# A change to a kernel

A Trainium2 kernel in raw Bass. Each change is traced through the code before it is run; then its result is given, and at the end why.

## The inputs

From the reference program:

~~~python
kernel_name = 'mk_perceiver_d1_seqx_r8_60ffd0'
~~~

The reference program's inputs, by name, type and shape:

~~~text
x: float32 [1, 128, 512]
ctx_4096: float32 [1, 2048, 512]
L0_xattn_Wq: float32 [1536, 512]
L0_xattn_Wk: float32 [384, 512]
L0_xattn_Wv: float32 [384, 512]
L0_xattn_Wo: float32 [512, 1536]
L0_attn_W_in: float32 [2048, 512]
L0_attn_conv_w: float32 [1024, 4]
L0_attn_conv_b: float32 [1024]
L0_attn_Wx: float32 [64, 1024]
L0_attn_dt_ln_w: float32 [32]
L0_attn_b_ln_w: float32 [16]
L0_attn_c_ln_w: float32 [16]
L0_attn_Wdt: float32 [1024, 32]
L0_attn_dt_bias: float32 [1024]
L0_attn_A: float32 [1024, 16]
L0_attn_D_param: float32 [1024]
L0_attn_W_out: float32 [512, 1024]
L0_ffn_gate_w: int32 [512, 1792]
L0_ffn_gate_z: int32 [4, 1792]
L0_ffn_gate_s: float32 [4, 1792]
L0_ffn_up_w: int32 [512, 1792]
L0_ffn_up_z: int32 [4, 1792]
L0_ffn_up_s: float32 [4, 1792]
L0_ffn_down_w: int32 [1792, 512]
L0_ffn_down_z: int32 [14, 512]
L0_ffn_down_s: float32 [14, 512]
~~~

## The kernel

This version passes the check below. Parts that the changes do not touch are left out, as marked.

~~~python
from contextlib import ExitStack
import concourse.bass as bass
from concourse import mybir
F32 = mybir.dt.float32
F32R = mybir.dt.float32r
I32 = mybir.dt.int32
ALU = mybir.AluOpType
ACT = mybir.ActivationFunctionType
AX_X = mybir.AxisListType.X
P = 128
T = 128
D = 512
KD = D // P
CTX = 2048
S = CTX + T
KV, G, HD = 4, 4, 96
HK = HD + 1
VW = HD + 2
CH = 256
NCH = 1 + CTX // CH
KT = S // P
NT = KV * KT
LAG = 4
NP = LAG + 1
# ... lines 25 to 30 stand in the diff
IT = I // P
GI = 4
ZC = 448
LATE = 8
FIRST = 8
CONV = ((0, 1), (2, 3), (4, 5), (6,), (7,))
SOFT = ((0, 2), (2, 4), (4, 8))
DT_B_C = ((0, R), (R, R + N), (R + N, R + 2 * N))
# ... lines 39 to 43 left out
def build(nc, A, out):
    with ExitStack() as ctx:
# ... lines 46 to 50 left out
        def at(offset, name, shape, dt=F32):
            with ExitStack() as hold:
                if offset:
                    count[0] += 1
                    hold.enter_context(nc.sbuf_tensor(f"skip{count[0]}", [P, offset // 4], F32))
                return hold.enter_context(nc.sbuf_tensor(name, shape, dt))
        class Row:
            def __init__(self, start):
                self.at = start
            def put(self, name, shape, dt=F32):
# ... lines 61 to 63 left out
                t = at(self.at, name, shape, dt)
                self.at += (n + 31) // 32 * 32
                return t
        fixed = Row(0)
        x_res = fixed.put("x_res", [P, D])
        x_n = fixed.put("x_n", [P, D])
        ident = fixed.put("ident", [P, P])
# ... lines 71 to 75 left out
        stats = fixed.put("stats", [P, 8])
        norm = fixed.put("norm", [P, 8])
# ... lines 78 to 88 left out
        kl_at = keys.at
        KL = keys.put("KL", [HK, KV, S], F32R)
        vh_at = keys.at
        VH = keys.put("VH", [P, KV, KT, VW], F32R)
        vl_at = keys.at
        VL = keys.put("VL", [P, KV, KT, VW], F32R)
        q_at = keys.at
        QH = keys.put("QH", [HK, KV, G * T], F32R)
        QL = keys.put("QL", [HK, KV, G * T], F32R)
        r_at = keys.at
        proj = Row(r_at)
# ... lines 100 to 104 left out
        att = Row(r_at)
        att.at += 3 * G * T * 4
# ... lines 107 to 109 left out
        rows_at = att.at
        w_gate3 = att.put("w_gate3", [P, I])
        w_up3 = att.put("w_up3", [P, I])
        o_raw_at = att.at
        o_raw = att.put("o_raw", [HK, G * T])
        ZB = D * 4
        homes = [at(r_at, "rows_a", [P, 2, D], I32), at(zs, "rows_b", [P, 2, D], I32),
                 at(q_at, "rows_c", [P, 2, KV * G * T], I32), at(q_at + ZB, "rows_d", [P, 2, KV * G * T], I32)]
        homes += [at(vl_at + 2 * ZB * i, f"rows_late{i}", [P, 2, D], I32) for i in range(LATE - 2)]
        w_gate = at(k_at, "w_gate", [P, KD - 1, I])
        w_up = at(kl_at, "w_up", [P, KD - 1, I])
        last_row = (KD - 1) * I * 4
        tail = KD * I * 4
        w_x = at(k_at + tail, "w_x", [P, DT, R + 2 * N])
        w_dt = at(k_at + tail + 2048, "w_dt", [R + 1, DI])
        w_dn = at(vh_at, "w_dn", [P, IT - 1, D])
        w_dnx = at(kl_at + tail, "w_dnx", [P, 1, D])
        w_inu = at(vl_at + ZB, "w_inu", [P, KD, DI])
        w_ing = [at(r_at + 2048 + 8192 * half, f"w_ing{half}", [P, KD, DI // 2]) for half in range(2)]
        mam = Row(r_at + 2048)
        B_b = mam.put("B_b", [P, N, T])
        C_b = mam.put("C_b", [P, N, T])
        mid = mam.at
        dA0 = mam.put("dA0", [P, N, T])
        mam.at += N * T * 4
        u_c = mam.put("u_c", [P, DT, T])
        w_out = [at(k_at + last_row, "w_out0", [P, 3, D]), at(kl_at + last_row, "w_out1", [P, 3, D]),
                 mam.put("w_out2", [P, DT - 6, D])]
        assert mam.at <= rows_at
        delta = at(q_at + 4096, "delta", [P, DT, T])
        sig = at(mid + 8192, "sig", [P, DT, T])
        d_diag = at(kl_at + tail + D * 4, "d_diag", [P, DT, P])
        dBu = [at(o, f"dBu{i}", [P, N, T]) for i, o in enumerate((vl_at, vl_at + 8192, q_at + 10240))]
        du = at(vl_at + 16384, "du", [P, DT, T])
        g_s = at(vl_at + 20480, "g_s", [P, DT, T])
        x_T = x_n[:, :].rearrange("p (k t) -> p k t", k=KD)
        small = Row(vl_at + 24576)
        sp = small.put("sp", [P, R + 2 * N])
        sq = small.put("sq", [P, R + 2 * N])
        dt_t = small.put("dt_t", [R + 1, T])
        y2 = [at(q_at + 2048 + 512 * i, f"y2{i}", [P, T]) for i in range(2)]
        ffn = Row(r_at)
# ... lines 152 to 154 left out
        assert ffn.at <= rows_at
        pairs = [pair(f"bank{i}") for i in range(4)]
        banks = [pairs[i // 2][:, i % 2 * 512:(i % 2 + 1) * 512] for i in range(8)]
        aux = [[banks[4], banks[5]], [banks[6], banks[7]]]
        scores = [banks[0], banks[1], banks[3]]
        names = (
            "x_in wk_in wv_in wo_in0 wo_in1 wout_in winu_in wing_in wing_late wx_in par_in ctx_in0 ctx_in1 wq_in0 wq_in1 "
            "zs_in0 zs_in1 zs_in2 zs_in3 zs_in4 zs_in5 zs_in6 zs_in7 zs_in8 zs_in9 wgate_in wup_in wdn_in out_done "
            "consts pads stat_ok rstd_ok xn_ok wk_split wv_split ctx_split wraw_free wq_free raw_free "
            "kv_filled kv_high kv_free aux_filled0 aux_filled1 aux_free0 aux_free1 q_high xT_copy wk_high "
# ... lines 165 to 171 stand in the diff
        aux_filled = [q["aux_filled0"], q["aux_filled1"]]
        aux_free = [q["aux_free0"], q["aux_free1"]]
        aux_items = []
# ... lines 175 to 185 left out
        mid = {(NCH - 1, 1): pre[NCH - 1], (NCH - 1, 2): [("mx", 0, NCH - 1)]}
        pre[NCH - 1] = [("nm", 0), ("mx", 1, 0)]
        for step in range(NT + LAG):
            todo = []
            h, t = step // KT, step % KT
# ... lines 191 to 194 left out
            if h >= 1 and t == LAG + 1:
                todo.append(("sm", h - 1))
            if h >= 1 and t in (LAG + 4, LAG + 7):
                todo.append(("pr", h - 1, int(t == LAG + 7)))
            step_extra[step] = todo
        add_aux(("xT",))
        for j in range(NCH):
            for it in mid.get((j, 1), []) + mid.get((j, 2), []) + pre[j]:
                add_aux(it)
        for step in range(NT + LAG):
# ... lines 205 to 207 left out
        for half in range(2):
            add_aux(("pr", KV - 1, half))
# ... lines 210 to 213 left out
        def projected(h):
            pair, k = aux_of(("pr", h, 1))
            return aux_filled[pair], k + 1
# ... lines 217 to 250 left out
            return q["pl_ok"], s + 1
        def u_bank(i):
            return banks[(0, 0, 1, 1, 6, 6, 7, 5)[i]]
# ... lines 254 to 259 stand in the diff
            if i == 0:
                return dA0[:, part * N // 2:(part + 1) * N // 2, :]
            return pairs[2 * part][:, :].rearrange("p (n t) -> p n t", n=N // 2)
        block = ctx.enter_context(nc.Block())
        @block.sync
        def _(sp_q):
            def load(dst, src, s):
                sp_q.dma_start(dst, src).then_inc(q[s], 16)
            load(x_res[:], A["x"], "x_in")
            load(w_raw[0][:], A["wk"], "wk_in")
            load(c_raw[0][:], A["ctx"][:, :, 0:CH], "ctx_in0")
            load(w_raw[1][:], A["wv"], "wv_in")
            load(c_raw[1][:], A["ctx"][:, :, CH:2 * CH], "ctx_in1")
            nq = 0
            for j in range(1, NCH):
                if nq < KV:
                    if nq < 2:
                        sp_q.wait_ge(q["wraw_free"], nq + 1)
                        sp_q.wait_ge(q["kv_filled"], 2 + nq)
                    else:
                        sp_q.wait_ge(q["wq_free"], nq - 1)
                    load(w_raw[nq % 2][:], A["wq"][:, :, nq * G * HD:(nq + 1) * G * HD], f"wq_in{nq % 2}")
                    nq += 1
                if j + 2 < NCH:
                    sp_q.wait_ge(q["raw_free"], j)
                    load(c_raw[(j + 1) % 2][:], A["ctx"][:, :, (j + 1) * CH:(j + 2) * CH], f"ctx_in{(j + 1) % 2}")
            load(conv_w[:], A["conv_w"], "par_in")
            load(conv_b[:], A["conv_b"], "par_in")
            load(a_par[:], A["a"], "par_in")
            load(d_par[:], A["d"], "par_in")
            load(ln_b[:, 0:R], A["ln_dt"].to_broadcast([P, R]), "par_in")
            load(ln_b[:, R:R + N], A["ln_b"].to_broadcast([P, N]), "par_in")
            load(ln_b[:, R + N:R + 2 * N], A["ln_c"].to_broadcast([P, N]), "par_in")
            sp_q.wait_ge(q["kv_filled"], kv_items_upto(NCH - 1))
            unit = 0
            def load_unit():
                nonlocal unit
                former = before_in_slot(unit)
                if former is not None:
                    sp_q.wait_ge(*scaled(former))
                kind, g, c = units[unit]
                n = D if kind == "down" else ZC
                for dst, src in ((zeros_at(unit), A[kind + "_z"]), (scales_at(unit), A[kind + "_s"])):
                    load(dst[:, 0:n], src[g:g + 1, c * n:(c + 1) * n].to_broadcast([P, n]), f"zs_in{slots[unit]}")
                unit += 1
            load(w_gate3[:].bitcast(I32), A["gate_w"][:, KD - 1, :], "wgate_in")
            load_unit()
            load_unit()
            load(w_up3[:].bitcast(I32), A["up_w"][:, KD - 1, :], "wup_in")
            while unit < FIRST:
                load_unit()
            load(WO[0][:], A["wo"][:, 0:G, :], "wo_in0")
            load(WO[1][:], A["wo"][:, G:2 * G, :], "wo_in1")
            for h in range(KV):
                sp_q.wait_ge(q["head_done"], h + 1)
                if h < KD - 1:
                    load(w_gate[:, h, :].bitcast(I32), A["gate_w"][:, h, :], "wgate_in")
                    for _ in range(3):
                        load_unit()
                    load(w_up[:, h, :].bitcast(I32), A["up_w"][:, h, :], "wup_in")
                if h == KV - 1:
                    sp_q.wait_ge(q["wing_in"], 16)
                    sp_q.wait_ge(q["wing_late"], 16)
                    sp_q.wait_ge(q["wx_in"], 48)
                    for m in range(2):
                        load(w_out[m][:], A["w_out"][:, 3 * m:3 * m + 3, :], "wout_in")
                lo, hi = down_tiles(h)
                load(w_dn[:, lo:min(hi, IT - 1), :].bitcast(I32), A["down_w"][:, lo:min(hi, IT - 1), :], "wdn_in")
                if hi == IT:
                    load(w_dnx[:].bitcast(I32), A["down_w"][:, IT - 1:IT, :], "wdn_in")
                while unit < by_pool and owner[unit] == h:
                    load_unit()
                if h + 2 < KV:
                    sp_q.wait_ge(*projected(h))
                    load(WO[h % 2][:], A["wo"][:, (h + 2) * G:(h + 3) * G, :], f"wo_in{h % 2}")
            sp_q.wait_ge(*projected(KV - 1))
            load(w_out[2][:], A["w_out"][:, 6:DT, :], "wout_in")
            load_unit()
            load_unit()
            sp_q.wait_ge(q["y_filled"], DT)
            sp_q.wait_ge(q["y2_ok"], DT)
            while unit < len(units):
                load_unit()
            sp_q.wait_ge(q["fin_ok"], 1)
            sp_q.dma_start(out, y_out[:]).then_inc(q["out_done"], 16)
            sp_q.wait_ge(q["out_done"], 16)
        @block.gpsimd
        def _(pool):
            pool.memset(ident[:], 0.0).then_inc(q["zero_ok"], 1)
# ... lines 349 to 352 left out
            pool.wait_ge(q["zero_ok"], 1)
            pool.affine_select(out=ident[:], in_=ident[:], compare_op=ALU.not_equal, fill=1.0, base=0,
# ... lines 355 to 357 left out
            for j in range(1, NCH):
                b = (j - 1) % 2
                pool.wait_ge(q[f"ctx_in{b}"], 16 * ((j - 1) // 2 + 1))
                if j >= 2:
                    pool.wait_ge(q["kv_filled"], kv_items_upto(j - 2))
                    pool.tensor_scalar(HH[j % 2][:], c_raw[b][:], 1.0, None, ALU.mult).then_inc(q["ctx_split"], 1)
# ... lines 364 to 373 left out
            def dequantise(u):
# ... lines 375 to 381 left out
                pool.wait_ge(q["deq_int"], u + 1)
                pool.tensor_copy(w, w.bitcast(I32)).then_inc(q["deq_cast"], 1)
                pool.wait_ge(q["deq_cast"], u + 1)
# ... lines 385 to 401 stand in the diff
                act.activation(dst, src, ACT.Ln, bias=e, scale=scale).then_inc(q["act_seq"], 1)
                seq[0] += 1
                act.wait_ge(q["act_seq"], seq[0])
                return act.activation(dst, dst, ACT.Exp, scale=-0.5)
            seq = [0]
            def chain(ins):
                ins.then_inc(q["act_seq"], 1)
                seq[0] += 1
                act.wait_ge(q["act_seq"], seq[0])
            def take_nT(k):
                act.wait_ge(q["nT_filled"], 2 * k)
                act.activation(x_T[:, 0:KD // 2, :], banks[4][:, 0:2 * T].rearrange("p (k t) -> p k t", k=2),
                               ACT.Copy).then_inc(q["nT_act"], 1)
# ... lines 415 to 417 left out
            rstd(stats[:, 7:8], norm[:, 0:1], eps[:, 0:1]).then_inc(q["rstd_ok"], 1)
            def evac_aux(item):
                pair, k = aux_of(item)
                act.wait_ge(aux_filled[pair], k + 1)
                src = aux[pair][0]
                if item[0] == "xT":
                    v = src[:, :].rearrange("p (k t) -> p k t", k=KD)
                    act.activation(x_nT[:], v, ACT.Copy).then_inc(q["xT_copy"], 1)
                    act.wait_ge(q["xT_copy"], 1)
                    act.sem_inc(aux_free[pair], 1)
                elif item[0] == "q":
                    for dst, v in query_moves(QH, src, item[1]):
                        last = act.activation(dst, v, ACT.Copy)
                    last.then_inc(q["q_high"], 1)
                elif item[0] == "nm":
                    act.activation(QH[HD:HK, item[1], :], src[HD:HK, :], ACT.Copy).then_inc(aux_free[pair], 1)
            evac_aux(("xT",))
            act.wait_ge(q["wk_in"], 16)
            for half in range(2):
                k = slice(KD // 2 * half, KD // 2 * (half + 1))
                act.activation(WKH[:, k, :], w_raw[0][:, k, :], ACT.Copy).then_inc(q["wk_high"], 1)
            act.wait_ge(q["ctx_in0"], 16)
            act.activation(HH[1][:], c_raw[0][:], ACT.Copy).then_inc(q["ctx_split"], 1)
            n = 0
            for j in range(NCH):
                lo, hi = chunk_cols(j)
                for part in range(kv_parts(j)):
                    act.wait_ge(q["kv_filled"], n + 1)
                    src = banks[n % 4]
                    if part < 2:
                        for dst, v in key_moves(KH, src, part, lo, hi):
                            last = act.activation(dst, v, ACT.Copy)
                        last.then_inc(q["kv_high"], 1)
                    else:
                        v = src[:, 0:KV * HD].rearrange("p (h d) -> p h d", h=KV)
                        act.activation(VH[:, :, lo // P + part - 2, 0:HD], v, ACT.Copy).then_inc(q["kv_high"], 1)
# ... lines 454 to 457 left out
            for s in range(NT + LAG):
                h, t = s // KT, s % KT
                if s < NT:
# ... lines 461 to 463 left out
                    if s >= NP:
                        act.wait_ge(q["pv_ok"], s - LAG)
                    act.activation(PH[s % NP][:], scores[s % 3][:, :], ACT.Exp, scale=SCALE)
                    act.activation(scores[s % 3][:, :], scores[s % 3][:, :], ACT.Exp, scale=SCALE).then_inc(q["exp_ok"], 1)
                if s >= LAG and (s - LAG) % KT == KT - 1:
                    hd = (s - LAG) // KT
                    act.wait_ge(q["head_done"], hd + 1)
                    if hd >= 1:
                        act.wait_ge(*projected(hd - 1))
                    act.activation(o_raw[:], banks[2][0:HK, :], ACT.Copy).then_inc(q["o_raw_ok"], 1)
                    if hd == KV - 2:
                        act.dma_start(w_inu[:], A["w_in"][:, :, 0:DI]).then_inc(q["winu_in"], 16)
                    elif hd == KV - 1:
                        act.wait_ge(*scaled(max(u for u in range(len(units)) if slots[u] == 0)))
                        for dst, src, done in ((w_ing[0][:], A["w_in"][:, :, DI:DI * 3 // 2], "wing_in"),
                                               (w_x[:], A["w_x"], "wx_in"),
                                               (w_dt[0:R, :], A["w_dt"], "wx_in"), (w_dt[R:R + 1, :], A["dt_bias"], "wx_in"),
                                               (w_ing[1][:], A["w_in"][:, :, DI * 3 // 2:2 * DI], "wing_late")):
                            act.dma_start(dst, src).then_inc(q[done], 16)
                for item in step_extra[s]:
                    if item[0] == "nm":
                        evac_aux(item)
            act.wait_ge(q["par_in"], 16 * 7)
            act.activation(conv_w[:], conv_w[:], ACT.Copy, scale=0.5)
            act.activation(conv_b[:], conv_b[:], ACT.Copy, scale=0.5).then_inc(q["conv_half"], 1)
            for i in range(DT):
                last = act.activation(d_diag[:, i, :], ident[:], ACT.Copy, scale=d_par[:, i:i + 1])
            last.then_inc(q["diag_ok"], 1)
            act.wait_ge(q["stat_ok"], 2)
            rstd(stats[:, 7:8], norm[:, 0:1], eps[:, 0:1]).then_inc(q["rstd_ok"], 1)
            take_nT(1)
            def sigmoid(dst, src):
                chain(act.activation(dst, src, ACT.Exp, scale=-1.0))
                chain(act.activation(dst, dst, ACT.Ln, bias=1.0))
# ... lines 498 to 500 left out
            for p in range(len(CONV) + 1):
# ... lines 502 to 507 left out
                if p >= 1:
                    sl = slice(CONV[p - 1][0], CONV[p - 1][-1] + 1)
                    act.wait_ge(q["conv_ok"], sl.stop)
                    act.activation(sig[:, sl, :], u_c[:, sl, :], ACT.Tanh).then_inc(q["sil_a"], 1)
            act.preload_act_table_set("natural_log_exp_and_others")
            def gate_sigmoid(half):
                act.wait_ge(q["g_filled"], half + 1)
                sigmoid(g_s[:, 4 * half:4 * half + 4, :],
                        banks[2 + half][:, :].rearrange("p (i t) -> p i t", i=4)).then_inc(q["gsil_a"], 1)
            act.wait_ge(q["ssm_filled"], 1)
            for a, (lo, hi) in enumerate(DT_B_C):
                last = act.activation(sq[:, lo:hi], banks[4][:, lo:hi], ACT.Square, scale=(hi - lo) ** -0.5,
                                      accum_out=norm[:, 2 + a:3 + a])
            chain(last)
            chain(act.activation(norm[:, 2:5], norm[:, 2:5], ACT.Ln, bias=eps[:, 1:2]))
            act.activation(norm[:, 2:5], norm[:, 2:5], ACT.Exp, scale=-0.5).then_inc(q["rms_ok"], 1)
            act.wait_ge(q["tr_filled"], 1)
# ... lines 525 to 534 stand in the diff
                act.wait_ge(q["bb_filled"], k + 1)
                dst, src = bcast(k)
                act.activation(dst, src, ACT.Copy).then_inc(q["bb_act"], 1)
            softplus_tail(0)
            def decays(i, part):
                if i >= 2:
                    act.wait_ge(q["scan_ok"], 2 * (i - 1) + part + 1)
                for m in range(part * N // 2, (part + 1) * N // 2):
                    last = act.activation(decay(i, part)[:, m % (N // 2), 1:T], delta[:, i, 1:T], ACT.Exp,
                                          scale=a_par[:, i, m:m + 1])
                last.then_inc(q["dA_ok"], 1)
# ... lines 546 to 576 stand in the diff
                if m >= 2:
                    act.wait_ge(q["h_part"], m - 1)
                act.activation(f_sig[m % 2][:, 0:n], banks[2 * (m % 2)][:, 0:n], ACT.Tanh, scale=0.5).then_inc(q["fs_a"], 1)
        @block.vector
        def _(dve):
            seq = [0]
            def chain(ins):
                ins.then_inc(q["dve_seq"], 1)
# ... lines 585 to 597 stand in the diff
                dve.tensor_copy(x_T[:, KD // 2:, :], banks[5][:, 0:2 * T].rearrange("p (k t) -> p k t",
                                                                                    k=2)).then_inc(q["nT_dve"], 1)
            dve.wait_ge(q["x_in"], 16)
            norm_rows(0)
            dve.wait_ge(q["consts"], 1)
            dve.tensor_copy(ident_r[:], ident[:]).then_inc(q["ident_ok"], 1)
            def wk_low(half):
                k = slice(KD // 2 * half, KD // 2 * (half + 1))
                dve.wait_ge(q["wk_high"], half + 1)
# ... lines 607 to 613 left out
            chain(dve.tensor_copy(WVH[:], w_raw[1][:]))
            chain(dve.tensor_tensor(WVL[:], w_raw[1][:], WVH[:].bitcast(F32), ALU.subtract))
            dve.sem_inc(q["wv_split"], 1)
            dve.sem_inc(q["wraw_free"], 1)
            def take_aux(item):
# ... lines 619 to 625 left out
                elif item[0] == "pr":
                    for m, bk in enumerate((a, b)):
                        if item[1] == KV - 1 and m == 0:
                            dve.wait_ge(q["tail_ok"], item[2] + 1)
                        elif item[1] == KV - 1:
                            dve.wait_ge(aux_filled[pair], k + 1)
                        dve.scalar_tensor_tensor(x_res[:], bk[:, :], r_sum[:, 2 * item[2] + m:2 * item[2] + m + 1],
                                                 x_res[:], ALU.mult, ALU.add).then_inc(q["x_acc"], 1)
# ... lines 634 to 641 left out
                elif item[0] == "mx":
                    _, h, j = item
                    lo, hi = chunk_cols(j)
# ... lines 645 to 655 left out
            def gate(half):
                sl = slice(4 * half, 4 * half + 4)
                dve.wait_ge(q["gsil_a"], half + 1)
                dve.tensor_tensor(g_s[:, sl, :], g_s[:, sl, :], banks[2 + half][:, :].rearrange("p (i t) -> p i t", i=4),
                                  ALU.mult).then_inc(q["gs_ok"], 1)
            def take_bcast(k):
                dve.wait_ge(q["bb_filled"], k + 1)
                dst, src = bcast(k)
                dve.tensor_copy(dst, src).then_inc(q["bb_dve"], 1)
            def zero_unit():
# ... lines 666 to 672 left out
                if scaled_by_dve(unit):
                    dve.wait_ge(q["deq_sub"], unit + 1 - by_pool)
                    dve.tensor_tensor(w, w, scales_at(unit)[:, 0:n], ALU.mult).then_inc(q["deq_dve"], 1)
                unit += 1
            n = 0
            for j in range(NCH):
                lo, hi = chunk_cols(j)
                for part in range(kv_parts(j)):
                    dve.wait_ge(q["kv_high"], n + 1)
                    src = banks[n % 4]
# ... lines 683 to 697 left out
            for s in range(NT + LAG):
# ... lines 699 to 702 left out
                if s < NT:
                    dve.wait_ge(q["exp_ok"], s + 1)
                    if s >= NP:
                        dve.wait_ge(q["pv_ok"], s - LAG)
# ... lines 707 to 714 left out
            dve.memset(dA0[:, :, 0:1], 0.0).then_inc(q["zero_ok"], 1)
            for p in range(len(CONV) + 1):
                if p < len(CONV):
                    dve.wait_ge(q["conv_a"], p + 1)
                    former = seq[0]
                    for shift in range(1, TAPS):
                        for i in CONV[p]:
# ... lines 722 to 724 left out
                            src = u_bank(i)
                            tap = dve.scalar_tensor_tensor(
                                u_c[:, i, shift:T], src[:, (i % 2) * T:(i % 2 + 1) * T - shift],
                                conv_w[:, i, TAPS - 1 - shift:TAPS - shift], u_c[:, i, shift:T], ALU.mult, ALU.add)
# ... lines 729 to 733 left out
                if p >= 1:
                    sl = slice(CONV[p - 1][0], CONV[p - 1][-1] + 1)
                    dve.wait_ge(q["sil_a"], p)
                    dve.scalar_tensor_tensor(u_c[:, sl, :], sig[:, sl, :], 1.0, u_c[:, sl, :],
                                             ALU.add, ALU.mult).then_inc(q["u_ok"], 1)
            dve.wait_ge(q["rms_ok"], 1)
            for a, (lo, hi) in enumerate(DT_B_C):
                dve.scalar_tensor_tensor(sp[:, lo:hi], banks[4][:, lo:hi], norm[:, 2 + a:3 + a], ln_b[:, lo:hi],
# ... lines 742 to 751 stand in the diff
            def grow(i, half):
# ... lines 753 to 764 stand in the diff
                    dve.wait_ge(q["y2_used"], i - 1)
                dve.tensor_tensor(y2[i % 2][:], banks[6 + i % 2][:, 0:T], g_s[:, i, :], ALU.mult).then_inc(q["y2_ok"], 1)
            def scan(i, part):
                n = slice(part * N // 2, (part + 1) * N // 2)
                flat = dBu[i % 3][:, n, :].rearrange("p n t -> p (n t)")
# ... lines 770 to 796 stand in the diff
                    softplus(2)
                if i in (2, 3):
                    gate(i - 2)
# ... lines 800 to 814 stand in the diff
            zero_unit()
            for m in range(ffn_groups()):
                n = min(GI, IT - GI * m) * T
                dve.wait_ge(q["fs_a"], m + 1)
                hs = h_T[:, GI * m:GI * m + n // T, :].rearrange("p i t -> p (i t)")
                chain(dve.scalar_tensor_tensor(f_sig[m % 2][:, 0:n], f_sig[m % 2][:, 0:n], 1.0, banks[2 * (m % 2)][:, 0:n],
                                               ALU.add, ALU.mult))
                for _ in range(2 if m < ffn_groups() - 1 else 0):
                    zero_unit()
                dve.wait_ge(q["up_filled"], m + 1)
# ... lines 825 to 830 stand in the diff
            def mm3(dst, wh, wl, xh, xl, start, stop):
                pe.matmul(dst, wh, xh, start=start, stop=False)
                pe.matmul(dst, wh, xl, start=False, stop=False)
                return pe.matmul(dst, wl, xh, start=False, stop=stop)
            def hold_clock(n):
                for _ in range(n):
                    pe.matmul(banks[0][:, 0:P], ident[:], ident[:], start=True, stop=True)
            def start_aux(item):
# ... lines 839 to 842 left out
                if item[0] == "xT":
                    pe.wait_ge(q["consts"], 1)
                    for k4 in range(KD):
                        pe.wait_ge(q["xn_ok"], 1 + k4 // 2)
                        last = pe.transpose(a[:, k4 * T:(k4 + 1) * T], x_n[:, k4 * P:(k4 + 1) * P], ident[:])
                elif item[0] == "q":
# ... lines 849 to 855 left out
                elif item[0] == "mx":
                    _, h, j = item
                    lo, hi = chunk_cols(j)
# ... lines 859 to 861 left out
                    for g in range(G):
                        bk = (a, b)[g // 2]
                        w = hi - lo
                        last = pe.matmul(bk[:, (g % 2) * w:(g % 2 + 1) * w], QH[0:HD, h, g * T:(g + 1) * T],
                                         KH[0:HD, h, lo:hi], start=True, stop=True)
                elif item[0] == "nm":
# ... lines 868 to 879 left out
                elif item[0] == "pr":
                    _, h, half = item
# ... lines 882 to 895 left out
            for j in range(NCH):
                lo, hi = chunk_cols(j)
# ... lines 898 to 940 left out
            for s in range(NT + LAG):
# ... lines 942 to 953 left out
                v = s - LAG
                if 0 <= v < NT:
                    hd, t = v // KT, v % KT
# ... lines 957 to 959 left out
                    last = mm3(banks[2][0:HK, :], VH[:, hd, t, 0:HK], VL[:, hd, t, 0:HK],
                               PH[v % NP][:], PL[v % NP][:], t == 0, t == KT - 1)
                    last.then_inc(q["pv_ok"], 1)
                    if t == KT - 1:
# ... lines 964 to 970 left out
            def transposes(k):
                for k4 in range(KD):
                    pe.wait_ge(q["xn_ok"], 2 * k + 1 + k4 // 2)
                    last = pe.transpose(banks[4 + k4 // 2][:, k4 % 2 * T:(k4 % 2 + 1) * T],
                                        x_n[:, k4 * P:(k4 + 1) * P], ident[:])
# ... lines 976 to 981 left out
            for i in range(DT):
# ... lines 983 to 985 left out
                    last = pe.matmul(u_bank(i)[:, (i % 2) * T:(i % 2 + 1) * T], w_inu[:, k4, i * P:(i + 1) * P],
                                     x_T[:, k4, :], start=(k4 == 0), stop=(k4 == KD - 1))
                if any(i == piece[-1] for piece in CONV):
                    last.then_inc(q["u_filled"], 1)
            pe.wait_ge(q["wing_in"], 16)
            def gate_tile(i):
                w = w_ing[i // 4][:, :, i % 4 * P:(i % 4 + 1) * P]
                for k4 in range(KD):
                    last = pe.matmul(banks[2 + i // 4][:, (i % 4) * T:(i % 4 + 1) * T], w[:, k4, :],
                                     x_T[:, k4, :], start=(k4 == 0), stop=(k4 == KD - 1))
                if i % 4 == 3:
                    last.then_inc(q["g_filled"], 1)
            def x_product(p):
                pe.wait_ge(q["u_ok"], p + 1)
                for m in CONV[p]:
                    last = pe.matmul(banks[4][:, 0:R + 2 * N], u_c[:, m, :], w_x[:, m, :],
                                     start=(m == 0), stop=(m == DT - 1))
                if p == len(CONV) - 1:
                    last.then_inc(q["ssm_filled"], 1)
            gate_tile(0)
            pe.wait_ge(q["wx_in"], 48)
            x_product(0)
            x_product(1)
            gate_tile(1)
            for p in range(2, len(CONV)):
                x_product(p)
            gate_tile(2)
            pe.wait_ge(q["spn_ok"], 1)
# ... lines 1014 to 1049 stand in the diff
                if i < 2:
                    pe.wait_ge(q["delta_ok"], 2 + i)
                else:
                    pe.wait_ge(q["y2_ok"], i - 1)
# ... lines 1054 to 1063 stand in the diff
                if i >= 1:
                    mamba_out(i - 1)
            mamba_out(DT - 1)
            def down(m):
                for i in range(GI * m, min(GI * m + GI, IT)):
# ... lines 1069 to 1072 left out
                    mm = pe.matmul(banks[5][:, :], h_T[:, i, :], w, start=first, stop=last)
                if m == ffn_groups() - 1:
                    mm.then_inc(q["down_filled"], 1)
# ... lines 1076 to 1081 stand in the diff
                    pe.wait_ge(*scaled(units.index((kind, KD - 2, (min(GI * m + GI, IT) * P - 1) // ZC))))
                    for c in range(min(GI, IT - GI * m)):
                        i = GI * m + c
                        for k4 in range(KD):
                            if m == side == c == 0:
                                half_ready(2, k4)
                            last = pe.matmul(banks[2 * (m % 2) + side][:, c * T:(c + 1) * T],
# ... lines 1089 to 1099 left out
def key_moves(dst, src, part, lo, hi):
    w = hi - lo
    if part == 0:
        moves = [(dst[0:HD, 0:2, lo:hi], src[0:HD, 0:2 * w].rearrange("p (h t) -> p h t", h=2))]
    else:
        moves = [(dst[0:HD, 2, lo:hi], src[0:HD, 0:w])]
    third = HD // (KV - 1)
    for m in range(2 - part):
        tile = 2 * part + m
        moves.append((dst[tile * third:(tile + 1) * third, KV - 1, lo:hi], src[HD:P, m * w:(m + 1) * w]))
    return moves
def query_moves(dst, src, h):
# ... lines 1112 to 1130 left out
def down_tiles(h):
    lo = (h * KT * VW) // D
    hi = ((h + 1) * KT * VW) // D
    return lo, (IT if h == KV - 1 else hi)
def units_of(h):
    u = [(k, h, c) for k in ("gate", "up") for c in range(I // ZC) if h < KD - 1]
    lo, hi = down_tiles(h)
# ... lines 1138 to 1142 left out
    def rows(a, parts=P):
# ... lines 1144 to 1185 left out
~~~

## The check

Each version is built for the chip and then run in the instruction-level simulator with its race detector on. The run must end, and the outputs must be finite and agree with the reference within bounds. A version can fail by a data race, a semaphore race, a deadlock, NaN or inf, wrong values, a read of memory that it has not written, or a refusal by the build. The simulator fills memory that was never written with NaN and refuses most reads of bytes that still belong to an earlier tile. The race detector takes semaphore waits and drains, with what follows from them, as order. Queue order serves between TensorE's matmuls and transposes, except in the row-tile case below; on another engine it does not order a compute instruction's write after an earlier compute instruction's read, whatever the distance. It also counts as data races, when nothing orders them, two engines on one PSUM bank and 32-partition quadrant, reads included; two matmuls from different row tiles of one tiling mode into one bank and quadrant; and two Pool instructions in which different Q7 cores both read or both write the same 16 partitions, the cores being counted from each operand's start partition. A wait on an engine's compute instruction covers its earlier compute instructions. Most reads of SBUF or PSUM bytes last written under another tensor's name are refused, padding included.

## Change 1, to the kernel above

~~~diff
--- before.py
+++ after.py
@@ -25,6 +25,7 @@
 DI = 1024
 DT = DI // P
 N = 16
+CP = 12
 R = 32
 TAPS = 4
 I = 1792
@@ -165,7 +166,7 @@
             "q_ok max_ok negmax_ok s_filled exp_ok pl_ok pv_ok head_done o_raw_ok x_acc ident_ok tail_ok conv_half "
             "deq_int deq_cast deq_sub deq_pool deq_dve nT_filled nT_act nT_dve u_filled g_filled conv_a conv_ok sil_a u_ok gsil_a gs_ok "
             "ssm_filled rms_ok spn_ok tr_filled dt_ok dt_one diag_ok delta_filled dl_a delta_ok du_ok "
-            "bb_filled bb_act bb_dve zero_ok dA_ok dBu_dve dBu_pool scan_ok yc_ok yc_pool y_filled y2_ok y2_used x2_ok "
+            "bb_filled bb_act bb_dve zero_ok dA_ok dBu_dve dBu_pool scan_ok yc_ok yc_pool y_filled x_new y2_ok y2_used x2_ok "
             "gate_filled up_filled fs_a h_part down_filled fin_ok act_seq dve_seq"
         ).split()
         q = {n: sem(n) for n in names}
@@ -254,6 +255,9 @@
         def bcast(k):
             return ((B_b if k < 4 else C_b)[:, 4 * (k % 4):4 * (k % 4) + 4, :],
                     banks[(0, 1, 4, 5)[k % 4]][:, :].rearrange("p (i t) -> p i t", i=4))
+        def z_of(k):
+            bank, col = ((5, 0), (6, 2 * T), (7, 0))[k]
+            return banks[bank][:, col:col + (SOFT[k][1] - SOFT[k][0]) * T].rearrange("p (i t) -> p i t", t=T)
         def parts_before(i):
             return i + (i > 0)
         def decay(i, part):
@@ -385,17 +389,25 @@
                 pool.tensor_tensor(w, w, scales_at(u)[:, 0:n], ALU.mult).then_inc(q["deq_pool"], 1)
             for u in range(by_pool):
                 dequantise(u)
-            for i in range(2, DT):
-                pool.wait_ge(q["yc_ok"], parts_before(i - 1))
-                pool.wait_ge(q["du_ok"], 2 if i < 4 else 3)
-                if i >= 3:
-                    pool.wait_ge(q["y_filled"], i - 2)
+            def outer(i):
+                pool.wait_ge(q["du_ok"], 1 if i < 2 else 2 if i < 4 else 3)
                 pool.tensor_tensor(dBu[i % 3][:], B_b[:], du[:, i:i + 1, :].to_broadcast([P, N, T]),
                                    ALU.mult).then_inc(q["dBu_pool"], 1)
-            pool.wait_ge(q["scan_ok"], 2 * (DT - 1))
-            half = slice(N // 2, N)
-            pool.tensor_tensor(dBu[(DT - 2) % 3][:, half, :], dBu[(DT - 2) % 3][:, half, :], C_b[:, half, :],
-                               ALU.mult).then_inc(q["yc_pool"], 1)
+            def share_of_c(i, lo, hi, scans):
+                n = slice(lo, hi)
+                pool.wait_ge(q["scan_ok"], 2 * i + scans)
+                pool.tensor_tensor(dBu[i % 3][:, n, :], dBu[i % 3][:, n, :], C_b[:, n, :],
+                                   ALU.mult).then_inc(q["yc_pool"], 1)
+            pool.wait_ge(q["bb_dve"], 3)
+            pool.wait_ge(q["bb_act"], 1)
+            outer(1)
+            outer(2)
+            for i in range(1, DT - 2):
+                share_of_c(i, CP, N, 2)
+                pool.wait_ge(q["y_filled"], i)
+                outer(i + 2)
+            share_of_c(DT - 2, N // 2, N, 2)
+            share_of_c(DT - 1, N // 4, N // 2, 1)
         @block.scalar
         def _(act):
             def rstd(src, dst, e, scale=1.0):
@@ -525,10 +537,8 @@
             act.activation(dt_t[0:R, :], banks[5][0:R, 0:T], ACT.Copy).then_inc(q["dt_ok"], 1)
             def softplus_tail(k):
                 sl = slice(*SOFT[k])
-                half = sl.start // 4
-                act.wait_ge(q["delta_filled"], half + 1)
-                z = banks[6 + half][:, (sl.start - 4 * half) * T:(sl.stop - 4 * half) * T]
-                chain(act.activation(sig[:, sl, :], z.rearrange("p (i t) -> p i t", t=T), ACT.Abs))
+                act.wait_ge(q["delta_filled"], k + 1)
+                chain(act.activation(sig[:, sl, :], z_of(k), ACT.Abs))
                 chain(act.activation(sig[:, sl, :], sig[:, sl, :], ACT.Exp, scale=-1.0))
                 act.activation(sig[:, sl, :], sig[:, sl, :], ACT.Ln, bias=1.0).then_inc(q["dl_a"], 1)
             def take_bcast(k):
@@ -546,31 +556,31 @@
             act.wait_ge(q["zero_ok"], 2)
             act.wait_ge(q["delta_ok"], 1)
             decays(0, 0)
-            take_bcast(2)
             take_bcast(3)
             decays(0, 1)
+            softplus_tail(1)
             for k in range(4, 8):
                 take_bcast(k)
-            act.wait_ge(q["bb_act"], 6)
-            act.wait_ge(q["bb_dve"], 2)
+            act.wait_ge(q["bb_act"], 5)
+            act.wait_ge(q["bb_dve"], 3)
             for part in range(2):
                 act.activation(decay(1, part)[:, :, 0:1], dA0[:, 0:N // 2, 0:1], ACT.Copy)
-            softplus_tail(1)
             decays(1, 0)
             decays(1, 1)
             softplus_tail(2)
-            gate_sigmoid(0)
             for i in range(2, DT):
                 if i in (2, 4):
                     act.wait_ge(q["delta_ok"], i // 2 + 1)
                 decays(i, 0)
                 decays(i, 1)
-                if i == 2:
-                    gate_sigmoid(1)
+                if i < 4:
+                    gate_sigmoid(i - 2)
             act.wait_ge(q["stat_ok"], 3)
             rstd(stats[:, 7:8], norm[:, 0:1], eps[:, 0:1]).then_inc(q["rstd_ok"], 1)
             act.preload_act_table_set("exp_and_others")
             take_nT(2)
+            act.wait_ge(q["xn_ok"], 6)
+            act.activation(x_res[:], banks[2][:, :], ACT.Copy).then_inc(q["x_new"], 1)
             for m in range(ffn_groups()):
                 n = min(GI, IT - GI * m) * T
                 act.wait_ge(q["gate_filled"], m + 1)
@@ -585,13 +595,14 @@
                 seq[0] += 1
                 dve.wait_ge(q["dve_seq"], seq[0])
             def norm_rows(k):
-                chain(dve.bn_stats(stats[:, 0:6], x_res[:]))
+                x = x_res[:, :] if k < 2 else banks[2][:, :]
+                chain(dve.bn_stats(stats[:, 0:6], x))
                 dve.bn_aggr(stats[:, 6:8], stats[:, 0:6]).then_inc(q["stat_ok"], 1)
                 dve.wait_ge(q["stat_ok"], k + 1)
                 dve.wait_ge(q["rstd_ok"], k + 1)
                 for half in range(2):
                     c = slice(half * D // 2, (half + 1) * D // 2)
-                    dve.tensor_scalar(x_n[:, c], x_res[:, c], stats[:, 6:7], norm[:, 0:1],
+                    dve.tensor_scalar(x_n[:, c], x[:, c], stats[:, 6:7], norm[:, 0:1],
                                       ALU.subtract, ALU.mult).then_inc(q["xn_ok"], 1)
             def take_nT(k):
                 dve.wait_ge(q["nT_filled"], 2 * k)
@@ -742,10 +753,8 @@
                                          ALU.mult, ALU.mult).then_inc(q["spn_ok"], 1)
             def softplus(k):
                 sl = slice(*SOFT[k])
-                half = sl.start // 4
                 dve.wait_ge(q["dl_a"], k + 1)
-                z = banks[6 + half][:, (sl.start - 4 * half) * T:(sl.stop - 4 * half) * T]
-                dve.scalar_tensor_tensor(delta[:, sl, :], z.rearrange("p (i t) -> p i t", t=T), 0.0, sig[:, sl, :],
+                dve.scalar_tensor_tensor(delta[:, sl, :], z_of(k), 0.0, sig[:, sl, :],
                                          ALU.max, ALU.add).then_inc(q["delta_ok"], 1)
                 dve.wait_ge(q["delta_ok"], k + 1)
                 dve.tensor_tensor(du[:, sl, :], delta[:, sl, :], u_c[:, sl, :], ALU.mult).then_inc(q["du_ok"], 1)
@@ -753,12 +762,13 @@
                 n = slice(half * N // 2, (half + 1) * N // 2)
                 dve.tensor_tensor(dBu[i][:, n, :], B_b[:, n, :], du[:, i:i + 1, :].to_broadcast([P, N // 2, T]),
                                   ALU.mult).then_inc(q["dBu_dve"], 1)
+            take_bcast(0)
             softplus(0)
-            take_bcast(0)
             take_bcast(1)
             dve.wait_ge(q["bb_dve"], 2)
             dve.wait_ge(q["du_ok"], 1)
             grow(0, 0)
+            take_bcast(2)
             def gate_out(i):
                 dve.wait_ge(q["y_filled"], i + 1)
                 if i >= 2:
@@ -770,27 +780,24 @@
                 dve.wait_ge(q["dA_ok"], 2 * i + part + 1)
                 dve.tensor_tensor_scan(flat, decay(i, part).rearrange("p n t -> p (n t)"), flat, 0.0,
                                        ALU.mult, ALU.add).then_inc(q["scan_ok"], 1)
-            def times_c(i, part, parts):
-                n = slice(part * N // parts, (part + 1) * N // parts)
-                dve.wait_ge(q["scan_ok"], 2 * i + 2 * (part + 1) // parts)
+            def times_c(i, lo, hi, scans):
+                n = slice(lo, hi)
+                dve.wait_ge(q["scan_ok"], 2 * i + scans)
                 dve.tensor_tensor(dBu[i % 3][:, n, :], dBu[i % 3][:, n, :], C_b[:, n, :], ALU.mult).then_inc(q["yc_ok"], 1)
             dve.wait_ge(q["dBu_dve"], 1)
             scan(0, 0)
-            dve.wait_ge(q["bb_act"], 2)
+            dve.wait_ge(q["bb_dve"], 3)
+            dve.wait_ge(q["bb_act"], 1)
             grow(0, 1)
             dve.wait_ge(q["dBu_dve"], 2)
             scan(0, 1)
-            grow(1, 0)
-            grow(1, 1)
             softplus(1)
-            dve.wait_ge(q["bb_act"], 4)
-            times_c(0, 0, 2)
-            dve.wait_ge(q["bb_act"], 6)
-            times_c(0, 1, 2)
-            dve.wait_ge(q["dBu_dve"], 4)
+            dve.wait_ge(q["bb_act"], 3)
+            times_c(0, 0, N // 2, 1)
+            dve.wait_ge(q["bb_act"], 5)
+            times_c(0, N // 2, N, 2)
             for i in range(1, DT - 1):
-                if i >= 2:
-                    dve.wait_ge(q["dBu_pool"], i - 1)
+                dve.wait_ge(q["dBu_pool"], i)
                 scan(i, 0)
                 scan(i, 1)
                 if i == 1:
@@ -800,15 +807,17 @@
                     dve.wait_ge(q["gs_ok"], i - 1)
                 if i >= 2:
                     gate_out(i - 2)
-                times_c(i, 0, 1 if i < DT - 2 else 2)
-            dve.wait_ge(q["dBu_pool"], DT - 2)
-            for part in range(2):
-                scan(DT - 1, part)
-                gate_out(DT - 3 + part)
-                times_c(DT - 1, part, 2)
+                times_c(i, 0, CP if i < DT - 2 else N // 2, 2)
+            dve.wait_ge(q["dBu_pool"], DT - 1)
+            scan(DT - 1, 0)
+            gate_out(DT - 3)
+            times_c(DT - 1, 0, N // 4, 1)
+            scan(DT - 1, 1)
+            gate_out(DT - 2)
+            for lo in (N // 2, CP):
+                times_c(DT - 1, lo, lo + N // 4, 2)
             gate_out(DT - 1)
             dve.wait_ge(q["y2_used"], DT)
-            chain(dve.tensor_tensor(x_res[:], banks[2][:, :], x_res[:], ALU.add))
             norm_rows(2)
             take_nT(2)
             zero_unit()
@@ -825,6 +834,7 @@
                 dve.scalar_tensor_tensor(hs, f_sig[m % 2][:, 0:n], 0.5, banks[2 * (m % 2) + 1][:, 0:n],
                                          ALU.mult, ALU.mult).then_inc(q["h_part"], 1)
             dve.wait_ge(q["down_filled"], 1)
+            dve.wait_ge(q["x_new"], 1)
             dve.tensor_tensor(y_out[:], banks[5][:, :], x_res[:], ALU.add).then_inc(q["fin_ok"], 1)
         @block.tensor
         def _(pe):
@@ -1014,36 +1024,41 @@
             pe.transpose(banks[5][0:R, 0:T], sp[:, 0:R], ident[:]).then_inc(q["tr_filled"], 1)
             def broadcast(k):
                 if k >= 4:
-                    pe.wait_ge(*((q["bb_dve"], k - 3) if k < 6 else (q["bb_act"], k - 5)))
+                    pe.wait_ge(*((q["bb_dve"], k - 3) if k < 7 else (q["bb_act"], 1)))
                 for m in range(4):
                     n = R + 4 * k + m
                     dst = banks[(0, 1, 4, 5)[k % 4]][:, m * T:(m + 1) * T]
                     last = pe.matmul(dst, sp[:, n:n + 1].to_broadcast([P, P]), ident[:], start=True, stop=True)
                 last.then_inc(q["bb_filled"], 1)
-            def delta_products(half):
-                for i in range(4 * half, 4 * half + 4):
-                    last = pe.matmul(banks[6 + half][:, (i % 4) * T:(i % 4 + 1) * T], w_dt[:, i * P:(i + 1) * P],
+            def delta_products(k):
+                for i in range(*SOFT[k]):
+                    last = pe.matmul(z_of(k)[:, i - SOFT[k][0], :], w_dt[:, i * P:(i + 1) * P],
                                      dt_t[:], start=True, stop=True)
                 last.then_inc(q["delta_filled"], 1)
+            pe.wait_ge(q["spn_ok"], 3)
+            broadcast(0)
             pe.wait_ge(q["dt_ok"], 1)
             pe.wait_ge(q["dt_one"], 1)
             delta_products(0)
+            broadcast(1)
+            broadcast(2)
+            pe.wait_ge(q["delta_ok"], 1)
+            broadcast(3)
+            delta_products(1)
+            delta_products(2)
+            for k in range(4, 8):
+                broadcast(k)
             gate_tile(3)
-            pe.wait_ge(q["spn_ok"], 3)
-            for k in range(4):
-                broadcast(k)
-            delta_products(1)
             pe.wait_ge(q["wing_late"], 16)
             for i in range(4, DT):
                 gate_tile(i)
-            for k in range(4, 8):
-                broadcast(k)
             def mamba_out(i):
                 pe.wait_ge(q["y2_ok"], i + 1)
                 if i == 0:
                     pe.wait_ge(q["gs_ok"], 1)
                     pe.wait_ge(q["wout_in"], 48)
-                last = pe.matmul(banks[2][:, :], y2[i % 2][:], w_out[i // 3][:, i % 3, :], start=(i == 0), stop=(i == DT - 1))
+                    pe.matmul(banks[2][:, :], ident[:], x_res[:], start=True, stop=False)
+                last = pe.matmul(banks[2][:, :], y2[i % 2][:], w_out[i // 3][:, i % 3, :], start=False, stop=(i == DT - 1))
                 last.then_inc(q["y2_used"], 1)
             pe.wait_ge(q["diag_ok"], 1)
             for i in range(DT):
@@ -1054,10 +1069,16 @@
                 pe.matmul(banks[6 + i % 2][:, 0:T], d_diag[:, i, :], u_c[:, i, :], start=True, stop=False)
                 pe.wait_ge(q["yc_ok"], parts_before(i) + 1)
                 for m in range(N):
-                    if m == N // 2 and i in (0, DT - 1):
-                        pe.wait_ge(q["yc_ok"], parts_before(i) + 2)
-                    elif m == N // 2 and i == DT - 2:
-                        pe.wait_ge(q["yc_pool"], 1)
+                    if i == 0 and m == N // 2:
+                        pe.wait_ge(q["yc_ok"], 2)
+                    elif 0 < i < DT - 2 and m == CP:
+                        pe.wait_ge(q["yc_pool"], i)
+                    elif i == DT - 2 and m == N // 2:
+                        pe.wait_ge(q["yc_pool"], i)
+                    elif i == DT - 1 and m == N // 4:
+                        pe.wait_ge(q["yc_pool"], i)
+                    elif i == DT - 1 and m >= N // 2 and m % 4 == 0:
+                        pe.wait_ge(q["yc_ok"], parts_before(i) + m // 4)
                     last = pe.matmul(banks[6 + i % 2][:, 0:T], ident[:], dBu[i % 3][:, m, :],
                                      start=False, stop=(m == N - 1))
                 last.then_inc(q["y_filled"], 1)
@@ -1076,6 +1097,8 @@
             hold_clock(12)
             transposes(2)
             for m in range(ffn_groups()):
+                if m == 1:
+                    pe.wait_ge(q["x_new"], 1)
                 if m >= 2:
                     pe.wait_ge(q["h_part"], m - 1)
                 for side, kind in enumerate(("gate", "up")):
~~~

### Trace

1. The diff, in order.
- Constants: `CP = 12`. Semaphores: `x_new` is added.
- `z_of(k)`: delta products move to bank 5 columns 0:256, bank 6 columns 256:512 and bank 7 columns 0:512.
- Pool: `outer(1..7)` fills `dBu[i % 3]`, and `share_of_c` multiplies parts by `C_b` (semaphores `dBu_pool`, `yc_pool`, `scan_ok`, `y_filled`).
- ScalarE: `softplus_tail` waits `delta_filled` k+1. Broadcast 2 moves to VectorE. The waits on `bb_act`/`bb_dve` become 5/3. `gate_sigmoid(0)` moves into the loop. `x_res` is copied from bank 2.
- VectorE: `norm_rows(2)` reads bank 2. Order changes for `take_bcast`, `grow`, `softplus` and `times_c`. The x_res add goes away.
- TensorE: broadcasts 0 to 7 and all delta products now come before `gate_tile(3)` and `gate_tile(4..7)`. x_res enters bank 2 by an identity matmul. `yc_ok`/`yc_pool` waits change, and `x_new` is awaited at m == 1.

2. Does `z_of` collide with other users of its banks?
- k=0, bank 5: the transpose in `[0:R, 0:T]` is read by ScalarE before `dt_ok`, and TensorE waits for `dt_ok`. Broadcast 3 overwrites bank 5 only after `delta_ok` 1, which follows both the Abs read (through `dl_a`) and VectorE's read.
- k=1, bank 6 and k=2, bank 7: their u tiles were consumed before `u_ok` 5, awaited in `x_product(4)`. The y group i=0 waits `delta_ok` 2 and i=1 waits 3.
- These close.

3. Broadcast counts. VectorE takes k=0,1,2, so `bb_dve` ends at 3. ScalarE takes 3..7, so `bb_act` ends at 5.
- Reuse of bank 0 (k=4) waits `bb_dve` 1, bank 1 (k=5) waits 2, bank 4 (k=6) waits 3, and bank 5 (k=7) waits `bb_act` 1.
- `decay(1, part)` in banks 0, 1, 4, 5 starts after `bb_act` 5 and `bb_dve` 3.
- The PSUM side closes.

4. Do the new broadcast positions respect the SBUF destinations? Layout first:
- `w_ing[half]` stands at `r_at + 2048 + 8192 * half` with shape `[P, KD, DI // 2]`, 4·512·4 = 8192 bytes. So w_ing0 covers r_at+2048 to r_at+10240, and w_ing1 covers r_at+10240 to r_at+18432.
- `mam = Row(r_at + 2048)`. `B_b` `[P, N, T]` is 16·128·4 = 8192 bytes, so it covers r_at+2048 to r_at+10240. `C_b` covers r_at+10240 to r_at+18432.
- B_b is exactly w_ing0, and C_b is exactly w_ing1.

5. The old order. `gate_tile(3)`, the last reader of w_ing0, came before broadcasts 0..3. Gate tiles 4..7, the readers of w_ing1, came before broadcasts 4..7, after `wing_late`. Each `take_bcast` waits `bb_filled`, so both weight halves were dead before B_b and C_b were written.

6. The new order on TensorE: `gate_tile(0..2)`, `broadcast(0)`, `delta_products(0)`, broadcasts 1, 2, 3, delta products 1 and 2, broadcasts 4..7, then `gate_tile(3)`.
- `take_bcast(0)` on VectorE: `dve.wait_ge(q["bb_filled"], 1)`, then `tensor_copy` into `B_b[:, 0:4, :]`, bytes 0 to 2048 of the w_ing0 range.
- `take_bcast(1)` and `take_bcast(2)` write B_b 4:8 and 8:12. ScalarE's `take_bcast(3)` writes 12:16.
- Together these replace all 8192 bytes of w_ing0, and nothing reloads it.

7. Could `gate_tile(3)` still run before the overwrite? Broadcast 6 waits `bb_dve` 3 and broadcast 7 waits `bb_act` 1. All four B_b writes have thus completed before broadcast 7 is issued, and `gate_tile(3)` comes after it. Its operand is `w_ing[3 // 4][:, :, 384:512]`, that is w_ing0 at columns 384:512 of each k4 row. For k4=0 those are bytes 1536 to 2048, last written as B_b element n=3. Every one of the 4 slices lies in bytes last written under the name B_b. The read is ordered after the writes, so on this pair there is no race but a certain read of another tensor's data.

8. The w_ing1 half. ScalarE's `take_bcast(4)` needs only `bb_filled` 5 and writes `C_b[:, 0:4, :]`. `gate_tile(4)` reads `w_ing[1]` later in TensorE order. TensorE's waits reach `bb_act` 1 only, so the C_b writes (`bb_act` 2 to 5) and gate tiles 4..7 are unordered. That is a data race, but its TensorE access follows `gate_tile(3)`.

9. The `wing_late` DMA against C_b. The old TensorE wait on `wing_late` preceded broadcasts 4..7 and now does not. Whether ScalarE gets that order another way, through the sync queue's later loads and VectorE's units, lies in left-out lines. This is a possible race, not settled.

10. Pool and VectorE handshakes.
- Pool `outer(1)` needs `du_ok` 1 and the whole of B_b. `outer(2)` needs `du_ok` 2, given by `softplus(1)` ahead of scan(1, 0). VectorE waits `dBu_pool` i for i = 1, 4 and, after the loop, 7; Pool makes seven increments.
- `share_of_c(1, 12, 16, 2)` waits `scan_ok` 4, which follows VectorE's wait for `bb_act` 5, so C_b is complete.
- `outer(3)` writes dBu0 after `y_filled` 1.
- `yc_ok` is 2 after i=0 and 8 after i=6. For i=7 the waits 9, 10, 11 match three `times_c`. `yc_pool` reaches 7 at `share_of_c(7, 4, 8, 1)`.
- These close with no cycle.

11. Gates. ScalarE runs `gate_sigmoid(0)` after `decays(2, 1)`, and VectorE's `gate(0)` stands after `scan(2, 1)`. For i=3, `decays(3, 0)` waits `scan_ok` 5, already given by `scan(2, 0)`. No deadlock.

12. Residual in bank 2. The identity matmul has `start=True` and comes after `gs_ok` 1, so the gate reads of bank 2 are over. The eight products follow with `start=False`. ScalarE's copy to x_res waits `xn_ok` 6, after VectorE's last bank 2 read. FFN m=1 waits `x_new` before writing bank 2, and the final add waits it too. Closed.

13. Weighing. The certain fault met first in TensorE order is `gate_tile(3)` reading w_ing0 after B_b has filled those bytes, with the waits in broadcasts 6 and 7 forcing that order on every schedule. The C_b race with gate tiles 4..7 ranks after it. The `wing_late` race would come earlier but is not certain. The forecast is a refused read of bytes that hold another tensor's data.

Verdict before the run: it reads memory that it has not written, or goes out of bounds (chance of passing: 3 in 100).

### Result

The version failed with a data race.

~~~text
RaceCondition: Single-core race (core 0)
WRITE(C_b) without proper synchronization with prior op WRITE(w_ing1) that updates wing_late to 16, but this WRITE only waited on wing_late >= 0. The prior op is SDMA packets on HWDGE queue of Activation (qActDynamicHW) engines 0,1,2,3,4,5,6,7,8,9,10,11,12,13,14,15 (#5 on engine 0).
Prior Instruction I-1085 : ACT DMACopy out=[dt.float32@w_ing1_set:[[2048, 128], [512, 4], [1, 512]]] in=[dt.float32@in_w_in_set+1536:[[2048, 512], [1, 1], [1, 512]]] queue=qActDynamicHW mode=Copy oob_is_err=True cce_op=AluOpType.bypass single_packet=False ant_dge_precooked=False  update:S[wing_late]+=16
Current Instruction I-1172 : ACT Activation wait:S[bb_filled]>=5 out=[dt.float32@C_b_set:[[2048, 128], [1, 512]]] in=[dt.float32@bank0_set:[[1024, 128], [1, 512]], 0, 1, 0] func=ActivationFunctionType.Copy  update:S[bb_act]++1
~~~

## Trying a fix

Step 9 raised this pair, and `wing_late >= 0` settles it: I-1172, waiting for `bb_filled` 5, writes `C_b` unordered after DMA I-1085 into `w_ing1`. The repair must put that wait and gate tiles 4..7 before broadcast 4, and, for step 7, `gate_tile(3)` before broadcast 0.

~~~diff
--- before.py
+++ after.py
@@ -1036,4 +1036,5 @@
                                      dt_t[:], start=True, stop=True)
                 last.then_inc(q["delta_filled"], 1)
+            gate_tile(3)
             pe.wait_ge(q["spn_ok"], 3)
             broadcast(0)
@@ -1047,10 +1048,9 @@
             delta_products(1)
             delta_products(2)
-            for k in range(4, 8):
-                broadcast(k)
-            gate_tile(3)
             pe.wait_ge(q["wing_late"], 16)
             for i in range(4, DT):
                 gate_tile(i)
+            for k in range(4, 8):
+                broadcast(k)
             def mamba_out(i):
                 pe.wait_ge(q["y2_ok"], i + 1)
~~~

Each `bb_filled` wait now covers the gate tiles that read the bytes it lets `B_b` or `C_b` replace, and from count 5 also the `wing_late` wait. The counts of `g_filled` and `bb_filled` stay. ScalarE issues the late DMA before these broadcasts, so the moved wait closes no cycle. The remaining risk is a hidden fault in the earlier `outer(1)` and `outer(2)` writes, whose former tenants rest on left-out lines; the odds stay good. Chance of passing: 83 in 100.

The patched version passed the check.

The run passes with both moves in place: the `wing_late` wait and gate tiles 4..7 now precede the `C_b` writes. This cures the fault and adds no semaphore wait. The word "must" in the plan is too strict, since broadcasts 4..7 write only PSUM: a ScalarE wait for `g_filled` 2 ahead of `take_bcast(4)` would also order the `C_b` writes (not run). Lost is the change's placing of broadcasts ahead of the gate tiles that share their bytes; broadcasts 0..3 still precede tiles 4..7. No run tested the `gate_tile(3)` move alone, and the patched version was not run on a chip.

## Why change 1 failed

A write into aliased bytes needs order after the load that fills them and after their last reader. The Trainium skill's DMA page says that only the full completion semaphore shows that a DMA's data has landed.

The passing kernel carried that order through TensorE: its wait on `wing_late` and gate tiles 4..7 stood ahead of broadcasts 4..7.

On a chip a late DMA could overwrite `C_b`. Gate tiles 4..7 could read `C_b` values as weights (not run). How likely the DMA is still in flight there is not shown.

The trace in hindsight. Step 13 went wrong. It put "`gate_tile(3)` reading w_ing0" first as the certain fault and set the `wing_late` race aside as "not certain", but I-1172 is a ScalarE instruction. It needs `bb_filled` 5, while `gate_tile(3)` stands behind `broadcast(7)`; nothing makes the refused read come before it.

Step 8 had already found `C_b` writes and gate tiles 4..7 unordered, and ranked that race by the position of its TensorE side alone.

Step 9 had the reported pair and left it as "not settled". The printed lines show the only TensorE wait on `wing_late` moved behind the broadcasts. The sync queue's `w_out` loads are awaited in `mamba_out`, later still. A path through the units was left to left-out lines; the message shows that none ordered this write.

Step 7's fault stands by arithmetic, though the failing run did not reach a message of its own for it. The patched version lacks it: `gate_tile(3)` precedes broadcast 0.

Step 10 misstates one list: VectorE waits `dBu_pool` i for every i from 1 to 6, not only for 1 and 4. Its count of seven Pool increments is right, and its conclusion is unaffected.

To carry over. When a change moves a semaphore wait or the readers of a buffer past the point that releases writes to aliased bytes, recheck the load's completion as well as the readers against the new writer. Rank faults by when each engine can reach them, not by one engine's program order.
